# A change to a kernel

A Trainium2 kernel in raw Bass. Each change is traced through the code before it is run; then its result is given, and at the end why.

## The inputs

The reference program's inputs, by name, type and shape:

~~~text
L0_attn_x: float32 [2, 1024, 256]
L0_attn_Wq: float32 [256, 2048]
L0_attn_Wk: float32 [256, 512]
L0_attn_Wv: float32 [256, 512]
L0_attn_Wo: float32 [2048, 256]
L0_attn_head_scale: float32 [1, 16, 1, 1]
L0_ffn_gamma: float32 [256]
L0_ffn_beta: float32 [256]
L0_ffn_mu: float32 [256, 16, 128]
L0_ffn_scale: float32 [1]
L0_ffn_W1: float32 [16, 256, 64]
L0_ffn_b1: float32 [16, 64]
L0_ffn_W2: float32 [16, 64, 256]
L0_ffn_b2: float32 [16, 256]
~~~

## The kernel

This version passes the check below. Parts that the changes do not touch are left out, as marked.

~~~python
from collections import Counter
from contextlib import ExitStack
import concourse.bass as bass
import numpy as np
from concourse import mybir
F32 = mybir.dt.float32
F32R = mybir.dt.float32r
BF16 = mybir.dt.bfloat16
ALU = mybir.AluOpType
ACT = mybir.ActivationFunctionType
AX_X = mybir.AxisListType.X
P = 128
BANK = 512
# ... lines 14 to 16 left out
PARTS = ((0, 0), (0, 1), (1, 0))
def plan_attention(sequences, heads, groups):
    plan, deferred, later = [], [], []
    total, share = sequences * heads, heads // groups
    tiles = [(w, p) for w in range(4) for p in range(w + 1)]
    flow = [(H, w, p) for H in range(total) for w, p in tiles]
    def settle():
        plan.extend(deferred)
        deferred[:] = later
        later.clear()
# ... lines 27 to 32 left out
        plan.extend([(kind, H) for kind in ("load_o", "scale_out", "out_hi", "out_lo")])
# ... lines 34 to 38 left out
    def top(H, i):
        plan.extend([("scores", H, i), ("max", H, i)])
        deferred.append(("exp", H, i))
    def weigh(H, w, p):
        plan.append(("weigh", H, w, p))
        if p == w:
            deferred.extend([("invert", H, w), ("mixed_hi", H, w), ("mixed_lo", H, w)])
    def output(H, *ws):
        plan.extend([("output", H, w) for w in ws])
        plan.extend([("add_output", H, w) for w in ws])
# ... lines 49 to 117 left out
    for step, (H, w, p) in enumerate(flow):
        n = step % len(tiles)
        following, ahead = H + 1 < total, H + 2 < total
# ... lines 121 to 183 left out
def attend(shared, gamma_d, beta_d, row_scale_d, nc, y_sb, slot_vectors, mu_loaded, mu_d, x_d, wq_d, wk_d, wv_d, wo_d, head_scale_d, cos_d, sin_d, ident_d, hidden_d):
    B, N, D = x_d.shape
    DH = P
    HEADS = wq_d.shape[1] // DH
    GROUPS = wk_d.shape[1] // DH
    SHARE = HEADS // GROUPS
    TILES = N // P
    KT = D // P
# ... lines 192 to 194 left out
    E, S = mu_d.shape[1:]
    plan = plan_attention(B, HEADS, GROUPS)
    kinds, at = {}, {}
    for item in plan:
        at[item] = kinds.get(item[0], 0)
        kinds[item[0]] = at[item] + 1
    def count(kind, *which):
        return at[(kind, *which)] + 1
# ... lines 203 to 208 left out
    for item in plan:
# ... lines 210 to 226 left out
    with ExitStack() as ctx:
        def sb(name, shape, dt=F32):
            return ctx.enter_context(nc.sbuf_tensor(name, shape, dt))
        def psum(name, shape, dt=F32):
            return ctx.enter_context(nc.psum_tensor(name, shape, dt))
        def sem(name):
            return ctx.enter_context(nc.semaphore(name))
        xT = (shared["xT"], sb("xT_1", [P, 2, KT, N], F32R))
        rows, units, ident, gamma, beta = (
# ... lines 236 to 256 left out
        hidden = sb("hidden", [P, N])
# ... lines 258 to 272 left out
        ring = psum("ring", [P, 4 * BANK])
        turned = psum("turned", [P, 2, BANK])
        mix = psum("mix", [P, 2, BANK])
        done = {kind: sem(f"{kind}_done") for kind in kinds}
# ... lines 277 to 496 left out
        def _(act):
# ... lines 498 to 500 left out
            for kind, *which in plan:
# ... lines 502 to 593 left out
                if kind == "exp":
# ... lines 595 to 602 left out
                    nc.scalar.activation(dst, tile, ACT.Exp,
                                         bias=neg_max[:, H % 2, i:i + 1], scale=-1.0, accum_out=row_sum[:, H % 2, i:i + 1]
                                         ).then_inc(done[kind], 1)
                if kind == "copy_a":
                    tile = tuple(which)
                    n, slot = flow_at[tile], slot_at[tile]
# ... lines 609 to 612 left out
                if kind == "exps_hi":
                    tile = tuple(which)
                    n, slot = flow_at[tile], slot_at[tile]
# ... lines 616 to 627 left out
        def _(dve):
# ... lines 629 to 632 left out
            def step(instruction):
                instruction.then_inc(dve_step, 1)
                steps[0] += 1
            def settle():
                dve.wait_ge(dve_step, steps[0])
            def variances():
                return mean_var[:, :, 1:2].rearrange("p t a -> p (t a)")
            for kind, *which in plan:
# ... lines 641 to 688 left out
                    nc.vector.tensor_tensor(xT[0][:, 1, :, cols], ring_cols(("turn_unit", j), 0, BANK).rearrange("p (c n) -> p c n", c=KT),
                                            xT[0][:, 0, :, cols].bitcast(F32), ALU.subtract).then_inc(done[kind], 1)
# ... lines 691 to 733 left out
                if kind == "copy_b":
                    tile = tuple(which)
                    n, slot = flow_at[tile], slot_at[tile]
# ... lines 737 to 740 left out
                if kind == "exps_lo":
                    tile = tuple(which)
                    n, slot = flow_at[tile], slot_at[tile]
# ... lines 744 to 751 left out
                if kind == "add_output":
# ... lines 753 to 756 left out
                    for t in range(2):
                        i = 2 * w + t
                        y_row = y_sb[:, H // HEADS * TILES + i, :]
                        last = nc.vector.scalar_tensor_tensor(y_row, ring_cols(("output", H, w), t * D, D), inv_sum[:, H % 2, i:i + 1],
                                                              y_row, ALU.mult, ALU.add)
                    last.then_inc(done[kind], 1)
        @block.gpsimd
        def _(pool):
# ... lines 765 to 768 left out
            for kind, *which in plan:
# ... lines 770 to 850 left out
                if kind == "rope_lo":
                    dst = kT[:, n % 2] if who == "k" else qT[:, n % QUERIES]
                    pool.wait_ge(done["rope_hi"], count("rope_hi", who, n))
                    nc.gpsimd.tensor_tensor(dst[:, 1, :], part, dst[:, 0, :].bitcast(F32), ALU.subtract).then_inc(done[kind], 1)
def plan_experts(sequences, experts, tiles):
    plan = []
    total, pairs = sequences * experts, tiles // 2
    units = total // 4
    def put(*items):
        plan.extend(items)
    def moments(b, ts):
        put(*[("stats", b, t) for t in ts])
# ... lines 863 to 879 stand in the diff
        if s in (0, 1, 2, 3):
            moments(1, (2 * s, 2 * s + 1))
        if s == 4:
            deviations(1)
        if s in (5, 6, 7, 8):
            put(("centre", 1, s - 5), ("gamma", 1, s - 5), ("beta", 1, s - 5))
        if s in (7, 8, 9, 10):
# ... lines 887 to 957 stand in the diff
    _, E, S = mu_d.shape
    with ExitStack() as keep:
        def stay(name, shape, dt=F32):
            return keep.enter_context(nc.sbuf_tensor(name, shape, dt))
        shared = {"xT": stay("xT", [P, 2, D // P, N], F32R), "rows": stay("rows", [P, N // P, D]), "units": stay("units", [P, 2, D]),
# ... lines 963 to 966 left out
def experts(nc, shared, y_sb, raw_mu, mu_loaded, mu_d, w1_d, b1_d, w2_d, b2_d, out_d):
    B, N, D = out_d.shape
    _, E, S = mu_d.shape
    H = w1_d.shape[2]
    TILES = N // P
    KT = D // P
    ES = E * S
# ... lines 974 to 980 stand in the diff
    for item in plan:
        at[item] = kinds.get(item[0], 0)
# ... lines 983 to 990 stand in the diff
    turned_at = {item: n for n, item in enumerate(turned_fills)}
    with ExitStack() as ctx:
        def sb(name, shape, dt=F32):
            return ctx.enter_context(nc.sbuf_tensor(f"ffn_{name}", shape, dt))
        def psum(name, shape, dt=F32):
# ... lines 996 to 1012 stand in the diff
        w2_sb = sb("w2_sb", [P, UNIT, D])
        run = sb("run", [P, N])
        peak_wide = sb("peak_wide", [P, N])
# ... lines 1016 to 1025 left out
        offset_1 = sb("offset_1", [P, B, TILES])
        offset_12 = sb("offset_12", [P, B, TILES])
        row_scale = sb("row_scale", [P, B, TILES])
# ... lines 1029 to 1035 stand in the diff
        ring = psum("ring2", [P, N])
        turned = psum("turned2", [P, 2, BANK])
        small = psum("small", [P, 2, BANK])
        spread_ps = psum("spread", [P, 2, BANK])
        done = {kind: sem(f"{kind}_done") for kind in kinds}
        consts_loaded, w1_loaded, w2_loaded, bias_ones_ready, slot_ones_ready = (
# ... lines 1042 to 1056 stand in the diff
            return small[:, small_at[item] % 2, :]
        def turned_at_item(item):
            return turned[:, turned_at[item] % 2, :]
        block = ctx.enter_context(nc.Block())
# ... lines 1061 to 1087 stand in the diff
            passes = [(c, a, m) for c in range(KT) for a, m in PARTS]
            def free_small(item):
                n = small_at[item]
                if n >= 2:
# ... lines 1092 to 1111 stand in the diff
                        first, half = which
                        widened = "widened_b" if half else "widened_a"
                        pe.wait_ge(done[widened], first + 1)
            for item in plan:
                kind, *which = item
                if kind == "turn_unit":
                    b, j = which
                    pe.wait_ge(done["later_unit"], j + 1)
                    free_turned(item)
                    for t in range(2):
                        for c in range(KT):
                            last = nc.tensor.transpose(turned_at_item(item)[:, (2 * c + t) * P:(2 * c + t + 1) * P],
                                                       units_at(b, j)[:, t, c * P:(c + 1) * P], ident[:, :])
# ... lines 1125 to 1142 stand in the diff
                if kind == "turn":
                    g, half = which
                    pe.wait_ge(done["exp"], g + 1)
                    free_turned(item)
                    for t in range(4):
# ... lines 1148 to 1174 stand in the diff
                        for c in range(KT):
                            last = nc.tensor.matmul(small_at_item(item)[0:H, k * S:(k + 1) * S], w1_sb[:, c, k, :],
                                                    gathered[:, c, k, :], start=c == 0, stop=c == KT - 1)
                    last.then_inc(done[kind], 1)
                if kind == "output":
                    v, pair = which
# ... lines 1181 to 1188 left out
                if kind == "peaks":
                    v, half = which
                    pe.wait_ge(done["run"], (v + 1) * UNIT)
# ... lines 1192 to 1196 left out
                if kind == "wide":
# ... lines 1198 to 1200 left out
                    for t in range(4):
                        last = nc.tensor.transpose(turned_at_item(item)[:, t * P:(t + 1) * P],
                                                   peak[:, v % 2, 4 * half + t:4 * half + t + 1].broadcast_to([P, P]), ident[:, :])
                    last.then_inc(done[kind], 1)
# ... lines 1205 to 1226 stand in the diff
                    act.wait_ge(done[before], count(before, b))
                    nc.scalar.activation(std[:, b, :], spread_sq[:, b, :], ACT.Sqrt).then_inc(done[kind], 1)
                if kind == "std_3":
                    (b,) = which
                    act.wait_ge(done["vary_3"], b + 1)
                    nc.scalar.activation(std[:, b, :], spread_sq[:, b, :], ACT.Sqrt).then_inc(done[kind], 1)
# ... lines 1233 to 1240 stand in the diff
                            act.wait_ge(done[kind], 2 * count(kind, *which))
                        nc.scalar.activation(flat(y_row(b, t)), flat(y_row(b, t)), ACT.Identity, bias=offset_1[:, b, t:t + 1],
                                             scale=inv_1[:, b, t:t + 1]).then_inc(normal_done, 1)
                if kind == "later_unit":
                    b, j = which
                    act.wait_ge(done["inv_length"], 1)
                    if j >= 2:
                        act.wait_ge(done["turn_unit"], count("turn_unit", b, j - 2))
# ... lines 1249 to 1261 left out
                if kind == "length":
                    (b,) = which
                    act.wait_ge(done["squares"], count("squares", b, TILES // 2 - 1))
                    nc.scalar.activation(std[:, b, :], squared[:, b, :], ACT.Sqrt).then_inc(done[kind], 1)
                if kind == "unit_hi":
                    b, j = which
                    act.wait_ge(done["turn_unit"], count("turn_unit", b, j))
                    act.wait_ge(done["logits"], b * E)
# ... lines 1270 to 1272 left out
                if kind == "exp":
                    (g,) = which
                    act.wait_ge(done["top"], g + 1)
# ... lines 1276 to 1282 stand in the diff
                    (g,) = which
# ... lines 1284 to 1293 stand in the diff
                    (v,) = which
                    act.wait_ge(done["hidden"], v + 1)
                    act.wait_ge(consts_loaded, 16)
                    if v:
                        act.wait_ge(done["output"], count("output", v - 1, 1))
                    for k in range(UNIT):
                        e = v % PER * UNIT + k
                        last = nc.scalar.activation(hidden[0:H, k, :], small_at_item(("hidden", v))[0:H, k * S:(k + 1) * S], ACT.Gelu,
                                                    bias=b1_sb[:, e:e + 1])
# ... lines 1303 to 1307 left out
                if kind == "widened_a":
                    (v,) = which
                    act.wait_ge(done["wide"], count("wide", v, 0))
                    if v:
                        act.wait_ge(done["shift"], v * UNIT)
# ... lines 1313 to 1320 stand in the diff
            def step(instruction):
                instruction.then_inc(dve_step, 1)
# ... lines 1323 to 1329 stand in the diff
                settle()
                step(nc.vector.bn_aggr(mean_var[:, b, t, :], bn[:, t % 2, :]))
            def variances(b):
# ... lines 1333 to 1342 stand in the diff
                if kind == "vary":
                    (b,) = which
                    settle()
# ... lines 1346 to 1380 left out
                    nc.vector.tensor_tensor(rowsT[:, 1, :, cols], turned_at_item(("turn_unit", b, j)).rearrange("p (c n) -> p c n", c=KT),
                                            rowsT[:, 0, :, cols].bitcast(F32), ALU.subtract).then_inc(done[kind], 1)
                if kind == "top":
                    (g,) = which
                    dve.wait_ge(done["logits"], g + 1)
                    if g >= 2:
                        dve.wait_ge(done["exp"], g - 1)
# ... lines 1388 to 1390 left out
                    nc.vector.tensor_scalar(one, one, inv_mu[:, g % E:g % E + 1], None, ALU.mult).then_inc(done[kind], 1)
                if kind == "run":
                    (g,) = which
                    dve.wait_ge(done["keep"], g + 1)
                    if g % UNIT == 0 and g:
                        dve.wait_ge(done["peaks"], count("peaks", g // UNIT - 1, 1))
                    one = kept(g // UNIT, g % UNIT)
                    if g % E == 0:
                        nc.vector.tensor_copy(run[:, :], one).then_inc(done[kind], 1)
# ... lines 1400 to 1435 stand in the diff
                    if v >= 2:
                        dve.wait_ge(done["wide"], count("wide", v - 2, 1))
# ... lines 1438 to 1440 left out
                if kind == "fade":
# ... lines 1442 to 1445 left out
                    nc.vector.tensor_tensor(fade[:, v % 2, :], peak[:, 1 - v % 2, :], peak[:, v % 2, :], ALU.subtract).then_inc(done[kind], 1)
                if kind == "widened_b":
                    (v,) = which
                    dve.wait_ge(done["wide"], count("wide", v, 1))
                    if v:
                        dve.wait_ge(done["shift"], v * UNIT)
                    nc.vector.tensor_copy(peak_wide[:, BANK:N], turned_at_item(("wide", v, 1))).then_inc(done[kind], 1)
# ... lines 1453 to 1473 left out
                if kind == "vary_3":
                    (b,) = which
                    weight = mixed[:, :, D:D + 1].rearrange("p t a -> p (t a)")
# ... lines 1477 to 1484 left out
                if kind == "inv_3":
                    (b,) = which
                    dve.wait_ge(done["std_3"], b + 1)
                    step(nc.vector.reciprocal(inv_1[:, b, :], std[:, b, :]))
                    settle()
                    nc.vector.tensor_tensor(inv_1[:, b, :], inv_1[:, b, :], inv_2[:, b, :], ALU.mult).then_inc(done[kind], 1)
                if kind == "normal_3":
                    b, half = which
                    dve.wait_ge(done["inv_3"], b + 1)
# ... lines 1494 to 1497 left out
        @block.gpsimd
        def _(pool):
# ... lines 1500 to 1508 stand in the diff
                    if kind == "beta":
                        pool.wait_ge(done["gamma"], count("gamma", b, j))
# ... lines 1511 to 1517 left out
                if kind == "shift":
                    v, k = which
                    pool.wait_ge(done["widened_a"], v + 1)
                    pool.wait_ge(done["widened_b"], v + 1)
                    pool.wait_ge(done["keep"], v * UNIT + k + 1)
                    nc.gpsimd.tensor_tensor(kept(v, k), kept(v, k), peak_wide[:, :], ALU.subtract).then_inc(done[kind], 1)
# ... lines 1524 to 1535 left out
def program(nc, x, wq, wk, wv, wo, head_scale, gamma, beta, mu, scale, w1, b1, w2, b2, cos, sin, ident, hidden, out):
    B, N, D = x.shape
    with (nc.sbuf_tensor("y_sb", [P, B * N // P, D], F32) as y_sb,
          nc.sbuf_tensor("exps_and_mu", [P, D // P, mu.shape[1] * mu.shape[2]], F32) as exps, nc.semaphore("mu_loaded") as mu_loaded):
# ... lines 1540 to 1562 left out
~~~

## The check

Each version is built for the chip and then run in the instruction-level simulator with its race detector on. The run must end, and the outputs must be finite and agree with the reference within bounds. A version can fail by a data race, a semaphore race, a deadlock, NaN or inf, wrong values, a read of memory that it has not written, or a refusal by the build. The simulator fills memory that was never written with NaN and refuses most reads of bytes that still belong to an earlier tile. The race detector takes semaphore waits and drains, with what follows from them, as order. Queue order serves between TensorE's matmuls and transposes, except in the row-tile case below; on another engine it does not order a compute instruction's write after an earlier compute instruction's read, whatever the distance. It also counts as data races, when nothing orders them, two engines on one PSUM bank and 32-partition quadrant, reads included; two matmuls from different row tiles of one tiling mode into one bank and quadrant; and two Pool instructions in which different Q7 cores both read or both write the same 16 partitions, the cores being counted from each operand's start partition. A wait on an engine's compute instruction covers its earlier compute instructions. Most reads of SBUF or PSUM bytes last written under another tensor's name are refused, padding included.

## Change 1, to the kernel above

~~~diff
--- before.py
+++ after.py
@@ -863,17 +863,29 @@
     def deviations(b):
         put(*[(kind, b) for kind in ("vary", "std_1", "inv_1", "std_2", "inv_2", "offsets")])
     def output(v, pair):
-        put(("output", v, pair), ("slot", v, pair))
+        put(("output", v, pair), ("slot_hi", v, pair), ("slot_lo", v, pair))
     def spread(v, ts):
         if 0 <= v < units:
             for t in ts:
                 put(("spread", v, t), ("combine", v, t))
                 if v % 4 == 3:
                     put(("finish", v // 4, t), ("stats_3", v // 4, t))
-    def weigh(v, k):
-        put(("weight", v, k))
+    def split_weights(v, ks):
+        put(*[("weight_hi", v, k) for k in ks])
+        put(*[("weight_lo_last" if v == units - 1 and k % 2 else "weight_lo", v, k) for k in ks])
+    def gather(pair):
+        put(("wide_inverse", pair), ("inverse_taken", pair), ("gather", pair), ("gathered", pair))
     def last_norm(b):
-        put(("vary_3", b), ("std_3", b), ("inv_3", b), ("normal_3", b, 0), ("normal_3", b, 1))
+        put(("vary_3", b), ("std_3", b), ("inv_3", b), ("normal_3", b, 0), ("normal_3", b, 1), ("store", b, 0), ("store", b, 1))
+    def split_mu(g):
+        if g < total:
+            put(("mu_hi", g), ("mu_lo", g))
+    def split_rows(b):
+        put(("rows_hi", b, 0), ("rows_lo", b, 0), ("rows_hi", b, 1), ("rows_lo", b, 1))
+    def turn_units(b, js):
+        put(*[("turn_unit", b, j) for j in js])
+        put(*[("unit_hi", b, j) for j in js])
+        put(*[("unit_lo", b, j) for j in js])
     def early(s):
         if sequences == 1:
             return
@@ -887,71 +899,73 @@
             put(("squares", 1, s - 7))
         if s == 11:
             put(("length", 1), ("inv_length", 1))
-        if s == 13:
+        if s == 12:
             put(("later_unit", 1, 0), ("later_unit", 1, 1))
-        if s == 14:
-            put(("turn_unit", 1, 0), ("unit_hi", 1, 0), ("turn_unit", 1, 1), ("unit_hi", 1, 1))
-            put(("unit_lo", 1, 0), ("unit_lo", 1, 1), ("later_unit", 1, 2), ("later_unit", 1, 3))
-    put(("mu_hi", 0), ("mu_lo_first",), ("mu_hi", 1), ("mu_lo", 1))
-    put(("logits", 0), ("top", 0), ("exp", 0), ("keep", 0), ("run", 0))
-    for i in range(2, 5):
-        put(("mu_hi", i), ("mu_lo", i))
-    for s in range(total + 9):
+        if s == 16:
+            split_rows(1)
+    put(("mu_hi", 0), ("mu_lo", 0), ("mu_hi", 1), ("mu_lo", 1))
+    put(("logits", 0), ("top", 0), ("exp", 0), ("keep", 0), ("run", 0), ("inverse", 0))
+    split_mu(2)
+    split_rows(0)
+    for s in range(total + 3):
         u, j = divmod(s, 4)
         v = u - 1
-        live, ahead, behind = s < total, s + 1 < total, 0 < s <= total
+        live, ahead = s < total, s + 1 < total
         ripe = 0 <= v < units
-        if behind:
-            put(("gather", s - 1), ("gathered", s - 1))
+        change = s == experts - 1 and sequences > 1
         if j == 3 and live:
             put(("peaks", u, 0), ("peaks", u, 1), ("peak", u, 0), ("peak", u, 1))
             if u % 4:
                 put(("fade", u), ("faded", u))
-        if j == 3:
-            spread(v, (2, 3))
         if live:
             for half in range(2):
-                put(("turn", s, half), ("turned", s, half))
+                put(("turn", s, half), ("turned_hi", s, half), ("turned_lo", s, half))
+        if change:
+            gather(s // 2)
+        if j == 1 and ripe:
+            split_weights(v, (0, 1))
+        if ahead:
+            put(("logits", s + 1), ("top", s + 1))
+        if s == experts - 2 and sequences > 1:
+            turn_units(1, (0, 1))
+            put(("later_unit", 1, 2), ("later_unit", 1, 3))
+        if ripe and j == 0:
+            put(("hidden", v))
+        if ripe and j == 1:
+            output(v, 0)
+            output(v, 1)
+        if j == 3 and live:
+            put(("wide", u, 0), ("widened_a", u), ("wide", u, 1), ("widened_b", u))
+            put(*[("shift_last" if not ahead and k % 2 else "shift", u, k) for k in range(4)])
+        if ahead:
+            put(("exp", s + 1), ("keep", s + 1))
+        if j == 2:
+            spread(v, (0, 1))
+        if j == 0:
+            spread(v - 1, (4, 5))
+        if ahead:
+            put(("run", s + 1), ("inverse", s + 1))
+        if j == 2:
+            spread(v, (2, 3))
         if j == 0:
             spread(v - 1, (6, 7))
-            if v >= 1 and (v - 1) % 4 == 3 and v - 1 < units:
+            if (v - 1) % 4 == 3 and 0 < v - 1 < units:
                 last_norm((v - 1) // 4)
-        if s == 15 and sequences > 1:
-            put(("turn_unit", 1, 2), ("unit_hi", 1, 2), ("turn_unit", 1, 3), ("unit_hi", 1, 3), ("unit_lo", 1, 2), ("unit_lo", 1, 3))
-        if ripe and j == 2:
-            output(v, 1)
-        if behind and j in (0, 3):
-            put(("turn_gathered", s - 1), ("take", s - 1))
-        if ripe and not ahead and j == 0:
+        if s == experts - 2 and sequences > 1:
+            turn_units(1, (2, 3))
+        if j in (1, 3) and live and not change:
+            gather(s // 2)
+        if ripe and j == 0:
             put(*[("weight", v, k) for k in range(4)])
-        if ripe and ahead and j == 1:
-            weigh(v, 1)
-        if ripe and ahead and j == 2:
-            weigh(v, 3)
-        if ahead:
-            put(("logits", s + 1), ("top", s + 1))
-        if behind and j in (1, 2):
-            put(("turn_gathered", s - 1), ("take", s - 1))
-        if ripe and j == 0:
-            put(("hidden", v))
-        if ahead:
-            put(("exp", s + 1), ("keep", s + 1), ("run", s + 1))
-        if ripe and j == 0:
             put(("gelu", v))
-            if ahead:
-                weigh(v, 0)
         if ripe and j == 1:
-            output(v, 0)
-            if ahead:
-                weigh(v, 2)
-        if j == 3 and live:
-            put(("wide", u, 0), ("widened_a", u), ("wide", u, 1), ("widened_b", u))
-            put(*[("shift", u, k) for k in range(4)])
-        if j == 2:
-            spread(v, (0, 1))
-        if j == 3:
-            spread(v, (4, 5))
+            split_weights(v, (2, 3))
+        if s + 4 < total:
+            put(("mu_load", s + 4))
+        split_mu(s + 3)
         early(s)
+    spread(units - 1, (4, 5, 6, 7))
+    last_norm(sequences - 1)
     return plan
 def soft_experts(nc, y_sb, raw_mu, mu_loaded, gamma_d, beta_d, mu_d, scale_d, w1_d, b1_d, w2_d, b2_d, ident_d, out_d):
     B, N, D = out_d.shape
@@ -974,7 +988,7 @@
     UNIT = 4
     UNITS = B * E // UNIT
     PER = E // UNIT
-    WIDE = D + 1
+    WIDE = D + 2
     assert S == P and KT == 2 and E == 16 and TILES == 8
     plan = plan_experts(B, E, TILES)
     kinds, at = {}, {}
@@ -983,8 +997,8 @@
         kinds[item[0]] = at[item] + 1
     def count(kind, *which):
         return at[(kind, *which)] + 1
-    SMALL = ("gather", "turn_gathered", "hidden", "output")
-    TURNED = ("turn", "turn_unit", "peaks", "wide")
+    SMALL = ("gather", "hidden", "output")
+    TURNED = ("turn", "turn_unit", "peaks", "wide", "wide_inverse")
     small_fills = [item for item in plan if item[0] in SMALL]
     small_at = {item: n for n, item in enumerate(small_fills)}
     turned_fills = [item for item in plan if item[0] in TURNED]
@@ -996,17 +1010,19 @@
             return ctx.enter_context(nc.psum_tensor(f"ffn_{name}", shape, dt))
         def sem(name):
             return ctx.enter_context(nc.semaphore(f"ffn_{name}"))
-        mu = sb("mu", [P, 2, KT, ES], F32R)
+        mu = sb("mu", [P, 3, 2, KT, S], F32R)
+        mu_next = sb("mu_next", [P, 2, KT, S])
         ident, gamma, beta, scale, inv_mu = (shared[name] for name in ("ident", "gamma", "beta", "scale", "inv_mu"))
         rowsT = shared["xT"]
-        rows = (shared["rows"], sb("rows_1", [P, TILES, D]))
+        rows = shared["rows"]
+        row_parts = sb("row_parts", [P, 2, TILES, D], F32R)
         kept_0 = sb("kept_0", [P, UNIT, N])
         kept_1 = raw_mu[:, :, :].rearrange("p c n -> p (c n)").rearrange("p (k n) -> p k n", k=UNIT)
-        kept_2 = sb("kept_2", [P, UNIT, N])
-        slots = sb("slots", [P, UNIT, WIDE])
-        dispatch = sb("dispatch", [P, TILES, S])
+        weights = sb("weights", [P, 2, UNIT, N], F32R)
+        slots = sb("slots", [P, 2, UNIT, WIDE], F32R)
+        dispatch = sb("dispatch", [P, 2, TILES, 2, S], F32R)
         exps = sb("exps", [P, N])
-        scaled = sb("scaled", [P, 2, D])
+        inverse_wide = sb("inverse_wide", [P, 2, S])
         gathered = sb("gathered", [P, KT, UNIT, S])
         hidden = sb("hidden_h", [P, UNIT, S])
         w1_sb = sb("w1_sb", [P, KT, UNIT, H])
@@ -1029,7 +1045,7 @@
         squared = sb("squared", [P, B, TILES])
         neg_max = sb("neg_max2", [P, 2])
         total = sb("total", [P, 2])
-        inv_total = sb("inv_total", [P, 2])
+        inv_total = sb("inv_total", [P, 4])
         peak = sb("peak", [P, 2, TILES])
         fade = sb("fade", [P, 2, TILES])
         inv_mix = sb("inv_mix", [P, TILES])
@@ -1042,15 +1058,15 @@
             sem("consts2_loaded"), sem("w1_loaded"), sem("w2_loaded"), sem("bias_ones_ready"), sem("slot_ones_ready"))
         dve_step, stored, normal_done = sem("dve_step2"), sem("stored"), sem("later_normal_done")
         def kept(v, k):
-            return (kept_0, kept_1, kept_2)[v % 3][:, k, :]
-        def chunk(i):
-            return slice(0, S) if i == 0 else slice(S, UNIT * S) if i == 1 else slice((i - 1) * BANK, i * BANK)
+            return (kept_1 if v % 2 else kept_0)[:, k, :]
+        def mu_of(g):
+            return raw_mu[:, :, g * S:(g + 1) * S] if g < UNIT else mu_next[:, g % 2]
         def y_row(b, t, n=1):
             return y_sb[:, b * TILES + t:b * TILES + t + n, :]
         def flat(tile):
             return tile.rearrange("p t d -> p (t d)")
         def rows_at(b, j):
-            return rows[b][:, 2 * j:2 * j + 2, :]
+            return rows[:, 2 * j:2 * j + 2, :]
         def units_at(b, j):
             return later[:, j % 2]
         def small_at_item(item):
@@ -1061,27 +1077,33 @@
         @block.sync
         def _(sp):
             sp.dma_start(b1_sb[:, :], b1_d.rearrange("e h -> h e"), allow_slow_non_contiguous=True).then_inc(consts_loaded, 16)
-            def load_weights(v):
+            def load_w1(v):
                 e = v % PER * UNIT
-                if v:
-                    sp.wait_ge(done["hidden"], v)
                 for c in range(KT):
                     sp.dma_start(w1_sb[:, c], w1_d[e:e + UNIT, c * P:(c + 1) * P, :].rearrange("e p h -> p e h")).then_inc(w1_loaded, 16)
-                if v:
-                    sp.wait_ge(done["output"], count("output", v - 1, 1))
+            def load_w2(v):
+                e = v % PER * UNIT
                 sp.dma_start(w2_sb[0:H], w2_d[e:e + UNIT].rearrange("e h d -> h e d")).then_inc(w2_loaded, 16)
                 sp.dma_start(w2_sb[H:H + 1], b2_d[e:e + UNIT].rearrange("(a e) d -> a e d", a=1)).then_inc(w2_loaded, 16)
-            def store(b):
-                for half in range(2):
+            load_w1(0)
+            load_w2(0)
+            for kind, *which in plan:
+                if kind == "mu_load":
+                    (g,) = which
+                    if g >= UNIT + 2:
+                        sp.wait_ge(done["mu_lo"], g - 1)
+                    sp.dma_start(mu_next[:, g % 2], mu_d.rearrange("(c p) e s -> p c e s", p=P)[:, :, g % E, :]).then_inc(done[kind], 16)
+                if kind == "hidden" and which[0] + 1 < UNITS:
+                    sp.wait_ge(done["hidden"], which[0] + 1)
+                    load_w1(which[0] + 1)
+                if kind == "output" and which[1] and which[0] + 1 < UNITS:
+                    sp.wait_ge(done["output"], count("output", *which))
+                    load_w2(which[0] + 1)
+                if kind == "store":
+                    b, half = which
                     sp.wait_ge(done["normal_3"], 2 * b + half + 1)
                     sp.dma_start(out_d[b].rearrange("(t p) d -> p t d", p=P)[:, 4 * half:4 * half + 4, :],
                                  y_sb[:, b * TILES + 4 * half:b * TILES + 4 * half + 4, :]).then_inc(stored, 16)
-            load_weights(0)
-            for v in range(1, UNITS):
-                load_weights(v)
-                if v % PER == 2 and v > PER:
-                    store(v // PER - 1)
-            store(B - 1)
             sp.wait_ge(stored, 2 * 16 * B)
         @block.tensor
         def _(pe):
@@ -1092,20 +1114,20 @@
                     kind, *which = small_fills[n - 2]
                     if kind == "gather":
                         pe.wait_ge(done["gathered"], count("gathered", *which))
-                    if kind == "turn_gathered":
-                        pe.wait_ge(done["take"], count("take", *which))
                     if kind == "hidden":
                         pe.wait_ge(done["gelu"], count("gelu", *which))
                     if kind == "output":
-                        pe.wait_ge(done["slot"], count("slot", *which))
+                        pe.wait_ge(done["slot_lo"], count("slot_lo", *which))
             def free_turned(item):
                 n = turned_at[item]
                 if n >= 2:
                     kind, *which = turned_fills[n - 2]
                     if kind == "turn":
-                        pe.wait_ge(done["turned"], count("turned", *which))
+                        pe.wait_ge(done["turned_lo"], count("turned_lo", *which))
                     if kind == "turn_unit":
                         pe.wait_ge(done["unit_lo"], count("unit_lo", *which))
+                    if kind == "wide_inverse":
+                        pe.wait_ge(done["inverse_taken"], count("inverse_taken", *which))
                     if kind == "peaks":
                         pe.wait_ge(done["peak"], count("peak", *which))
                     if kind == "wide":
@@ -1125,18 +1147,14 @@
                     last.then_inc(done[kind], 1)
                 if kind == "logits":
                     (g,) = which
-                    e = g % E
                     if g == E:
                         pe.wait_ge(done["unit_lo"], TILES // 2)
-                    if g == 0:
-                        pe.wait_ge(done["mu_lo_first"], 1)
-                    if g == 1 or g < E and e and e % UNIT == 0:
-                        pe.wait_ge(done["mu_lo"], e // UNIT + 1)
+                    pe.wait_ge(done["mu_lo"], g + 1)
                     if g:
                         pe.wait_ge(done["keep"], g)
                     for half in range(N // BANK):
                         for n, (c, a, m) in enumerate(passes):
-                            last = nc.tensor.matmul(ring[:, half * BANK:(half + 1) * BANK], mu[:, a, c, e * S:(e + 1) * S],
+                            last = nc.tensor.matmul(ring[:, half * BANK:(half + 1) * BANK], mu[:, g % 3, a, c, :],
                                                     rowsT[:, m, c, half * BANK:(half + 1) * BANK],
                                                     start=n == 0, stop=n == len(passes) - 1)
                     last.then_inc(done[kind], 1)
@@ -1148,27 +1166,30 @@
                         last = nc.tensor.transpose(turned_at_item(item)[:, t * P:(t + 1) * P],
                                                    exps[:, (4 * half + t) * P:(4 * half + t + 1) * P], ident[:, :])
                     last.then_inc(done[kind], 1)
+                if kind == "wide_inverse":
+                    (pair,) = which
+                    pe.wait_ge(done["inverse"], 2 * pair + 2)
+                    free_turned(item)
+                    for k in range(2):
+                        at_k = (2 * pair + k) % 4
+                        last = nc.tensor.transpose(turned_at_item(item)[:, k * S:(k + 1) * S],
+                                                   inv_total[:, at_k:at_k + 1].broadcast_to([P, P]), ident[:, :])
+                    last.then_inc(done[kind], 1)
                 if kind == "gather":
-                    (g,) = which
-                    pe.wait_ge(done["turned"], count("turned", g, 1))
-                    if g == E:
-                        pe.wait_ge(done["squares"], TILES // 2)
-                    free_small(item)
-                    for t in range(TILES):
-                        last = nc.tensor.matmul(small_at_item(item)[:, 0:D], dispatch[:, t, :], rows[g // E][:, t, :],
-                                                start=t == 0, stop=t == TILES - 1)
-                    last.then_inc(done[kind], 1)
-                if kind == "turn_gathered":
-                    (g,) = which
-                    pe.wait_ge(done["gathered"], g + 1)
+                    (pair,) = which
+                    pe.wait_ge(done["turned_lo"], count("turned_lo", 2 * pair + 1, 1))
+                    pe.wait_ge(done["rows_lo"], count("rows_lo", 2 * pair // E, 1))
                     free_small(item)
                     for c in range(KT):
-                        last = nc.tensor.transpose(small_at_item(item)[:, c * S:(c + 1) * S], scaled[:, g % 2, c * P:(c + 1) * P],
-                                                   ident[:, :])
+                        for t in range(TILES):
+                            for k, (a, m) in enumerate(PARTS):
+                                last = nc.tensor.matmul(small_at_item(item)[:, c * 2 * S:(c + 1) * 2 * S], row_parts[:, a, t, c * P:(c + 1) * P],
+                                                        dispatch[:, m, t].rearrange("p k s -> p (k s)"),
+                                                        start=t == 0 and k == 0, stop=t == TILES - 1 and k == 2)
                     last.then_inc(done[kind], 1)
                 if kind == "hidden":
                     (v,) = which
-                    pe.wait_ge(done["take"], (v + 1) * UNIT)
+                    pe.wait_ge(done["gathered"], 2 * v + 2)
                     pe.wait_ge(w1_loaded, (v + 1) * KT * 16)
                     free_small(item)
                     for k in range(UNIT):
@@ -1205,22 +1226,45 @@
                 if kind == "spread":
                     v, t = which
                     if t == 0:
-                        pe.wait_ge(done["weight"], count("weight", v, UNIT - 1))
-                        pe.wait_ge(done["slot"], count("slot", v, 1))
-                        pe.wait_ge(slot_ones_ready, 1)
+                        if v + 1 < UNITS:
+                            pe.wait_ge(done["weight_lo"], count("weight_lo", v, UNIT - 1))
+                        else:
+                            pe.wait_ge(done["weight_lo"], count("weight_lo", v, 2))
+                            pe.wait_ge(done["weight_lo_last"], 2)
+                        pe.wait_ge(done["slot_lo"], count("slot_lo", v, 1))
+                        pe.wait_ge(slot_ones_ready, 2)
                     if count(kind, *which) > 2:
                         pe.wait_ge(done["combine"], count(kind, *which) - 2)
                     for k in range(UNIT):
-                        last = nc.tensor.matmul(spread_ps[:, t % 2, 0:WIDE], kept(v, k)[:, t * P:(t + 1) * P], slots[:, k, :],
-                                                start=k == 0, stop=k == UNIT - 1)
+                        for n, (a, m) in enumerate(PARTS):
+                            last = nc.tensor.matmul(spread_ps[:, t % 2, 0:WIDE], weights[:, a, k, t * P:(t + 1) * P], slots[:, m, k, :],
+                                                    start=k == 0 and n == 0, stop=k == UNIT - 1 and n == 2)
                     last.then_inc(done[kind], 1)
         @block.scalar
         def _(act):
             for item in plan:
                 kind, *which = item
                 if kind == "mu_hi":
-                    (i,) = which
-                    nc.scalar.activation(mu[:, 0, :, chunk(i)], raw_mu[:, :, chunk(i)], ACT.Copy).then_inc(done[kind], 1)
+                    (g,) = which
+                    if g >= UNIT:
+                        act.wait_ge(done["mu_load"], 16 * (g - UNIT + 1))
+                    if g >= 3:
+                        act.wait_ge(done["logits"], g - 2)
+                    nc.scalar.activation(mu[:, g % 3, 0], mu_of(g), ACT.Copy).then_inc(done[kind], 1)
+                if kind == "rows_hi":
+                    b, half = which
+                    if b:
+                        act.wait_ge(done["squares"], TILES // 2)
+                        act.wait_ge(done["gather"], E // 2)
+                    ts = slice(4 * half, 4 * half + 4)
+                    nc.scalar.activation(row_parts[:, 0, ts, :], rows[:, ts, :], ACT.Copy).then_inc(done[kind], 1)
+                if kind == "turned_hi":
+                    g, half = which
+                    act.wait_ge(done["turn"], count("turn", g, half))
+                    if g >= 2:
+                        act.wait_ge(done["gather"], g // 2)
+                    nc.scalar.activation(dispatch[:, 0, 4 * half:4 * half + 4, g % 2, :],
+                                         turned_at_item(("turn", g, half)).rearrange("p (t s) -> p t s", s=S), ACT.Copy).then_inc(done[kind], 1)
                 if kind in ("std_1", "std_2"):
                     (b,) = which
                     before = "vary" if kind == "std_1" else "inv_1"
@@ -1233,8 +1277,9 @@
                 if kind == "centre":
                     b, j = which
                     act.wait_ge(done["offsets"], 1)
+                    act.wait_ge(done["rows_lo"], 2)
                     for t in (2 * j, 2 * j + 1):
-                        nc.scalar.activation(rows[b][:, t, :], flat(y_row(b, t)), ACT.Identity, bias=offset_12[:, b, t:t + 1],
+                        nc.scalar.activation(rows[:, t, :], flat(y_row(b, t)), ACT.Identity, bias=offset_12[:, b, t:t + 1],
                                              scale=inv_12[:, b, t:t + 1]).then_inc(done[kind], 1)
                     for t in (2 * j, 2 * j + 1):
                         if t == 2 * j:
@@ -1276,7 +1321,7 @@
                     if g:
                         act.wait_ge(done["turn"], count("turn", g - 1, 1))
                     if g >= 2:
-                        act.wait_ge(done["gathered"], g - 1)
+                        act.wait_ge(done["inverse"], g - 1)
                     nc.scalar.activation(exps[:, :], ring[:, :], ACT.Exp, bias=neg_max[:, g % 2:g % 2 + 1],
                                          scale=inv_mu[:, g % E:g % E + 1], accum_out=total[:, g % 2:g % 2 + 1]).then_inc(done[kind], 1)
                 if kind == "keep":
@@ -1284,10 +1329,10 @@
                     v, k = divmod(g, UNIT)
                     act.wait_ge(done["exp"], g + 1)
                     if v == 1:
-                        act.wait_ge(done["mu_lo"], 4)
-                        act.wait_ge(done["mu_lo_first"], 1)
-                    if v >= 3:
-                        act.wait_ge(done["spread"], count("spread", v - 3, TILES - 1))
+                        act.wait_ge(done["mu_hi"], UNIT)
+                        act.wait_ge(done["mu_lo"], UNIT)
+                    if v >= 2:
+                        act.wait_ge(done["weight_lo"], count("weight_lo", v - 2, k))
                     nc.scalar.activation(kept(v, k), ring[:, :], ACT.Copy, scale=inv_mu[:, g % E:g % E + 1]
                                          ).then_inc(done[kind], 1)
                 if kind == "gelu":
@@ -1313,8 +1358,15 @@
                     nc.scalar.activation(peak_wide[:, 0:BANK], turned_at_item(("wide", v, 0)), ACT.Copy).then_inc(done[kind], 1)
                 if kind == "weight":
                     v, k = which
-                    act.wait_ge(done["shift"], count("shift", v, k))
+                    shifted = "shift" if ("shift", v, k) in at else "shift_last"
+                    act.wait_ge(done[shifted], count(shifted, v, k))
                     nc.scalar.activation(kept(v, k), kept(v, k), ACT.Exp).then_inc(done[kind], 1)
+                if kind == "weight_hi":
+                    v, k = which
+                    act.wait_ge(done["weight"], count("weight", v, k))
+                    if v:
+                        act.wait_ge(done["spread"], count("spread", v - 1, TILES - 1))
+                    nc.scalar.activation(weights[:, 0, k, :], kept(v, k), ACT.Copy).then_inc(done[kind], 1)
         @block.vector
         def _(dve):
             steps = [0]
@@ -1323,7 +1375,8 @@
                 steps[0] += 1
             def settle():
                 dve.wait_ge(dve_step, steps[0])
-            nc.vector.memset(slots[:, :, D:WIDE], 1.0).then_inc(slot_ones_ready, 1)
+            nc.vector.memset(slots[:, 0, :, D:WIDE].bitcast(F32), 1.0).then_inc(slot_ones_ready, 1)
+            nc.vector.memset(slots[:, 1, :, D:WIDE].bitcast(F32), 0.0).then_inc(slot_ones_ready, 1)
             nc.vector.memset(hidden[H:H + 1, :, :], 1.0).then_inc(bias_ones_ready, 1)
             def moments(source, b, t):
                 step(nc.vector.bn_stats(bn[:, t % 2, :], source))
@@ -1333,10 +1386,6 @@
                 return mean_var[:, b, :, 1:2].rearrange("p t a -> p (t a)")
             for item in plan:
                 kind, *which = item
-                if kind == "mu_lo_first":
-                    dve.wait_ge(done["mu_hi"], 1)
-                    nc.vector.tensor_tensor(mu[:, 1, :, chunk(0)], raw_mu[:, :, chunk(0)], mu[:, 0, :, chunk(0)].bitcast(F32), ALU.subtract
-                                            ).then_inc(done[kind], 1)
                 if kind == "stats":
                     b, t = which
                     moments(flat(y_row(b, t)), b, t)
@@ -1400,36 +1449,62 @@
                     else:
                         dve.wait_ge(done["run"], g)
                         nc.vector.tensor_tensor(run[:, :], run[:, :], one, ALU.max).then_inc(done[kind], 1)
-                if kind == "turned":
+                if kind == "turned_lo":
                     g, half = which
-                    dve.wait_ge(done["turn"], count("turn", g, half))
-                    if g:
-                        dve.wait_ge(done["gather"], g)
-                    nc.vector.tensor_copy(flat(dispatch[:, 4 * half:4 * half + 4, :]), turned_at_item(("turn", g, half))).then_inc(done[kind], 1)
-                if kind == "gathered":
+                    ts = slice(4 * half, 4 * half + 4)
+                    dve.wait_ge(done["turned_hi"], count("turned_hi", g, half))
+                    nc.vector.tensor_tensor(dispatch[:, 1, ts, g % 2, :], turned_at_item(("turn", g, half)).rearrange("p (t s) -> p t s", s=S),
+                                            dispatch[:, 0, ts, g % 2, :].bitcast(F32), ALU.subtract).then_inc(done[kind], 1)
+                if kind == "inverse":
                     (g,) = which
                     dve.wait_ge(done["exp"], g + 1)
-                    step(nc.vector.reciprocal(inv_total[:, g % 2:g % 2 + 1], total[:, g % 2:g % 2 + 1]))
-                    settle()
-                    dve.wait_ge(done["gather"], g + 1)
-                    if g >= 2:
-                        dve.wait_ge(done["turn_gathered"], g - 1)
-                    nc.vector.tensor_scalar(scaled[:, g % 2, :], small_at_item(("gather", g))[:, 0:D], inv_total[:, g % 2:g % 2 + 1], None, ALU.mult
-                                            ).then_inc(done[kind], 1)
-                if kind == "take":
-                    (g,) = which
-                    v, k = divmod(g, UNIT)
-                    dve.wait_ge(done["turn_gathered"], g + 1)
+                    if g >= 4:
+                        dve.wait_ge(done["wide_inverse"], g // 2 - 1)
+                    nc.vector.reciprocal(inv_total[:, g % 4:g % 4 + 1], total[:, g % 2:g % 2 + 1]).then_inc(done[kind], 1)
+                if kind == "inverse_taken":
+                    (pair,) = which
+                    dve.wait_ge(done["wide_inverse"], pair + 1)
+                    if pair:
+                        dve.wait_ge(done["gathered"], pair)
+                    nc.vector.tensor_copy(inverse_wide[:, :, :], turned_at_item(("wide_inverse", pair))[:, 0:2 * S].rearrange("p (k s) -> p k s", k=2)
+                                          ).then_inc(done[kind], 1)
+                if kind == "gathered":
+                    (pair,) = which
+                    v, ks = pair // 2, slice(pair % 2 * 2, pair % 2 * 2 + 2)
+                    dve.wait_ge(done["gather"], pair + 1)
+                    dve.wait_ge(done["inverse_taken"], pair + 1)
                     if v:
                         dve.wait_ge(done["hidden"], v)
-                    nc.vector.tensor_copy(gathered[:, :, k, :], small_at_item(("turn_gathered", g))[:, 0:D].rearrange("p (c n) -> p c n", c=KT)).then_inc(done[kind], 1)
-                if kind == "slot":
+                    for c in range(KT):
+                        last = nc.vector.tensor_tensor(gathered[:, c, ks, :],
+                                                       small_at_item(("gather", pair))[:, c * 2 * S:(c + 1) * 2 * S].rearrange("p (k s) -> p k s", k=2),
+                                                       inverse_wide[:, :, :], ALU.mult)
+                    last.then_inc(done[kind], 1)
+                if kind == "slot_hi":
                     v, pair = which
                     dve.wait_ge(done["output"], count("output", v, pair))
                     if v:
                         dve.wait_ge(done["spread"], count("spread", v - 1, TILES - 1))
-                    nc.vector.tensor_copy(slots[:, 2 * pair:2 * pair + 2, 0:D],
+                    nc.vector.tensor_copy(slots[:, 0, 2 * pair:2 * pair + 2, 0:D],
                                          small_at_item(("output", v, pair)).rearrange("p (k d) -> p k d", k=2)).then_inc(done[kind], 1)
+                if kind == "slot_lo":
+                    v, pair = which
+                    dve.wait_ge(done["slot_hi"], count("slot_hi", v, pair))
+                    ks = slice(2 * pair, 2 * pair + 2)
+                    nc.vector.tensor_tensor(slots[:, 1, ks, 0:D], small_at_item(("output", v, pair)).rearrange("p (k d) -> p k d", k=2),
+                                            slots[:, 0, ks, 0:D].bitcast(F32), ALU.subtract).then_inc(done[kind], 1)
+                if kind == "shift_last":
+                    v, k = which
+                    dve.wait_ge(done["widened_a"], v + 1)
+                    dve.wait_ge(done["widened_b"], v + 1)
+                    dve.wait_ge(done["keep"], v * UNIT + k + 1)
+                    dve.wait_ge(done["run"], v * UNIT + k + 1)
+                    nc.vector.tensor_tensor(kept(v, k), kept(v, k), peak_wide[:, :], ALU.subtract).then_inc(done[kind], 1)
+                if kind == "weight_lo_last":
+                    v, k = which
+                    dve.wait_ge(done["weight_hi"], count("weight_hi", v, k))
+                    nc.vector.tensor_tensor(weights[:, 1, k, :], kept(v, k), weights[:, 0, k, :].bitcast(F32), ALU.subtract
+                                            ).then_inc(done[kind], 1)
                 if kind == "peak":
                     v, half = which
                     dve.wait_ge(done["peaks"], count("peaks", v, half))
@@ -1500,9 +1575,19 @@
             for item in plan:
                 kind, *which = item
                 if kind == "mu_lo":
-                    (i,) = which
-                    pool.wait_ge(done["mu_hi"], i + 1)
-                    nc.gpsimd.tensor_tensor(mu[:, 1, :, chunk(i)], raw_mu[:, :, chunk(i)], mu[:, 0, :, chunk(i)].bitcast(F32), ALU.subtract
+                    (g,) = which
+                    pool.wait_ge(done["mu_hi"], g + 1)
+                    nc.gpsimd.tensor_tensor(mu[:, g % 3, 1], mu_of(g), mu[:, g % 3, 0].bitcast(F32), ALU.subtract).then_inc(done[kind], 1)
+                if kind == "rows_lo":
+                    b, half = which
+                    pool.wait_ge(done["rows_hi"], count("rows_hi", b, half))
+                    ts = slice(4 * half, 4 * half + 4)
+                    nc.gpsimd.tensor_tensor(row_parts[:, 1, ts, :], rows[:, ts, :], row_parts[:, 0, ts, :].bitcast(F32), ALU.subtract
+                                            ).then_inc(done[kind], 1)
+                if kind == "weight_lo":
+                    v, k = which
+                    pool.wait_ge(done["weight_hi"], count("weight_hi", v, k))
+                    nc.gpsimd.tensor_tensor(weights[:, 1, k, :], kept(v, k), weights[:, 0, k, :].bitcast(F32), ALU.subtract
                                             ).then_inc(done[kind], 1)
                 if kind in ("gamma", "beta"):
                     b, j = which
~~~

### Trace

1. Diff inventory, in order.
 - Plan helpers: `slot` splits into `slot_hi`/`slot_lo`; `split_weights`, `gather(pair)`, `split_mu`, `split_rows`, `turn_units` and store items are new.
 - The loop is reordered and ends at `total + 3`.
 - `WIDE` becomes 258; the small ring loses `turn_gathered`; the turned ring gains `wide_inverse`.
 - Buffers: `mu` becomes 3 slots, `mu_next` 2 slots, one `rows`, new `row_parts`, `weights`, `inverse_wide`; `slots` and `dispatch` are doubled; `kept_2` is gone; `inv_total` becomes 4 wide.
 - SP walks the plan: `mu_load`, weight loads, stores.
 - PE: new waits, `wide_inverse`, transposed `gather`, three-pass `spread`.
 - ACT: `mu_hi`, `rows_hi`, `turned_hi`, `weight_hi`. DVE: the lo halves, `inverse`, `gathered`, the `_last` kinds. Pool: `mu_lo`, `rows_lo`, `weight_lo`.
 Values: B=2, E=16, total 32, UNITS 8.

2. Does any wait name a later plan item? `mu_hi(3)` at s=0 needs `logits >= 1`, put earlier. `mu_load(g)` at s=g-4 needs `mu_lo` of g-2, put at s=g-5. `logits(16)` needs 4 `unit_lo`, all put at s=14. `unit_hi(1,0)` needs 16 logits, and logits(15) stands before it at s=14. `gather(7)` at s=15 needs `inverse(15)`, put at s=14. `keep(8)` at s=7 needs `weight_lo(0,0)`, put at s=5. Store (0,0) at s=20 follows its `normal_3`. The printed waits all point back, so no cycle appears.

3. Small ring: gather0, gather1, hidden0, output(0,0), output(0,1), gather2, gather3, and so on. hidden0 waits for `gathered` of pair 0, output(0,1) for gelu 0, and gather2 for `slot_lo(0,0)`. Each reader is the last reader of its bank. In a gather bank, c=1 starts after c=0 has finished, in disjoint columns; the Trainium skill's PSUM page states that `first_mm` clears bits, not data, so c=0 survives.

4. Turned ring: ACT reads in `turned_hi`, then DVE reads after `dve.wait_ge(done["turned_hi"], ...)`, and `free_turned` waits for `turned_lo`. `wide_inverse` is released by `inverse_taken`. ACT and DVE never share a bank unordered there.

5. Dispatch reuse: `turned_hi(2)` waits `gather >= 1`, `turned_hi(16)` waits `gather >= 8`, and gather(7) is put at s=15. Slots g%2 are then free. The DVE half follows `turned_hi`.

6. `rows` is now single. May `centre` overwrite batch 0's rows early? `act.wait_ge(done["rows_lo"], 2)` covers both Pool reads, which themselves waited for ACT's own reads. Batch 1's `rows_hi` waits for four squares and eight gathers, so `row_parts` is free. Gather pair 8 waits `count("rows_lo", 1, 1)` = 4. The left-out readers of rows are not judged.

7. Kept buffers: unit v reuses v-2. `keep` waits `weight_lo(v-2,k)`, which follows `weight_hi`, `weight`, `shift`. For the raw_mu overlay at v=1, `mu_hi >= 4` and `mu_lo >= 4` close the reads of g 0 to 3. The one name raw_mu stays.

8. `weights` and `slots` are single. `weight_hi(1,0)` at s=9 waits spread(0,7), put at s=8; `slot_hi` has the same wait. Last unit: `weight_lo` holds k=0 and 2, `weight_lo_last` k=1 and 3; spread(7,0) waits for both kinds. `shift_last` likewise splits unit 7 only, and `weight` picks the right name. `widened` waits at most `shift >= 28`, all ordinary shifts of units 0 to 6.

9. `inverse(4)` rewrites column 0 of `inv_total` after `wide_inverse >= 1`, pair 0. `exp(g)` waits `inverse >= g-1`, so `total` is safe. `inverse_taken` waits for the previous `gathered`. `hidden(v)` waits `gathered >= 2v+2`, and the next unit's `gathered` waits `hidden >= v+1`.

10. Space: removed 32768+8192+16384+4096+4112+2048 = 67600 bytes per partition; added 6144+2048+16384+32768+8256+16384+1024 = 83008. Growth is about 15.4 KB. The total cannot be formed from the printed lines; roughly 12 KB left under 208 KiB is a guess.

11. Operands: SBUF inputs start at partition 0, Pool touches only SBUF, and each DVE subtraction has at most one PSUM input. Matmuls pair F32R with F32R. The memsets fill `slots` columns 256 and 257 through a F32 bitcast; how the builder treats that view is not printed.

12. SP weight loads: `load_w1` posts two DMAs of 16 each, and PE waits `(v + 1) * KT * 16`, the whole sum of everything issued; the next load waits for `hidden`, which itself waited for that sum. No partial total is waited for. `stored` is awaited only at 64.

13. `mu_load`: each load does `.then_inc(done[kind], 16)` on a single semaphore. By hand: `mu_load(4)` at s=0 and `mu_load(5)` at s=1 both skip `if g >= UNIT + 2`, since 4 and 5 are below 6. No other SP item stands between them; the first `hidden` is at s=4. Both are issued back to back and are in flight together. ACT's `mu_hi(4)` waits `16 * (4 - 4 + 1)` = 16, and `mu_hi(5)` waits 32.

14. Can the 16 be met by the wrong increments? Issue order on SP is not completion order. The Trainium skill's DMA page says each participating engine posts its own +1, completion is not FIFO per issuing engine, and with two DMAs in flight on one semaphore a wait for the first can be filled by early parts of the second. So 16 can be a mix of loads 4 and 5, and `mu_hi(4)` may read an incomplete `mu_next[:, 0]`.

15. Does a later wait restore it? `mu_load(6)` waits `mu_lo >= 5`, which rests on `mu_hi(4)` and its wait for 16; nothing orders load 5 before load 6's issue. Then loads 5 and 6 share the semaphore while `mu_hi(5)` waits for 32. The pattern recurs on every load up to g=31. The two slots protect the bytes against overwriting, not the identity of the increments.

16. Weighing: plan order, PSUM rings and buffer reuse close on printed waits. The one open place is `done["mu_load"]`: two outstanding DMAs and a wait for a partial total. The unordered increments exist on every schedule, and they come before any wrong value that might follow; the same fault also leaves a data race on `mu_next`, but the ambiguous wait is its root. The forecast is a semaphore race at `mu_hi(4)`; the doubt is whether the detector takes same-queue DMA increments as ordered.

Verdict before the run: it fails with a semaphore race (chance of passing: 24 in 100).

### Result

The version failed with a semaphore race.

~~~text
SemaphoreRace: Activation (I-17181) waits for semaphore $195 ffn_mu_load_done >= 16, which can be met by SP (I-14078) (incremented it to 16) and also by SP (I-14079) (incremented it to 32): on hardware the wait may pass after either.
~~~

## Trying a fix

Steps 13 and 14 found this: the waited 16 is `mu_hi(4)`'s, I-14078 is likely load 4, I-14079 load 5. Each load must be issued only after all earlier `mu_load` increments arrive. A wait in SP's `mu_load` branch supplies that for every g, without new semaphores or counts.

~~~diff
--- before.py
+++ after.py
@@ -1091,4 +1091,6 @@
                 if kind == "mu_load":
                     (g,) = which
+                    if g > UNIT:
+                        sp.wait_ge(done["mu_load"], 16 * (g - UNIT))
                     if g >= UNIT + 2:
                         sp.wait_ge(done["mu_lo"], g - 1)
~~~

Load 5 is issued only after 16 has arrived, load 6 after 32, and so on to load 31 after 432. Every uncounted increment then follows the counted ones, so each `mu_hi` wait is unambiguous. SP waits only for a DMA it already issued, so no cycle arises, and no space is added. `w1_loaded` and `stored` are awaited at whole sums. The remaining risk is a second race in left-out lines that the first stop hid. Chance of passing: 77 in 100.

The patched version passed the check.

The run confirms that one mu load in flight at a time clears the race, and no hidden second fault showed; the patched version was not run on a chip. This is a cure, but it gives up the overlap of two mu loads, and SP's later weight loads and stores also stand behind the new wait. "Each load must be issued only after all earlier `mu_load` increments arrive" holds for one shared semaphore with a `mu_hi` wait for each load's 16; a semaphore per slot would also do.

## Why change 1 failed

The deciding rule comes from the DMA page of the Trainium skill: a wait for a partial total on a semaphore that in-flight DMAs share does not identify which one landed. Before the change no `mu_load` existed: the mu parts were made from the resident `raw_mu`, so nothing was streamed through two slots. On hardware `mu_hi(4)` could read stale bytes of `mu_next[:, 0]`.

The trace in hindsight. The forecast was right. Steps 13 and 14 decided it, and both hold. The printed lines correct two others. Step 1's "doubled" is wrong for `dispatch`, which goes from `[P, TILES, S]` to `[P, 2, TILES, 2, S]`, four times the size, as the 4096 and 16384 of step 10 have it. Step 11's "Matmuls pair F32R with F32R" holds for `logits`, `gather` and `spread`, while `hidden` pairs `w1_sb` with `gathered`, both F32. The recount agrees: 67600 bytes removed and 83008 added (leaving out the 8 bytes by which `inv_total` grows and the 32 by which `mixed` grows), `stored` awaited at 64 for B = 2, 28 ordinary shifts in units 0 to 6.

Three steps lean on unprinted lines: step 4's "never share a bank unordered" (several readers of the turned ring), step 10's "roughly 12 KB" (a guess, as the total cannot be formed) and step 12's "No partial total is waited for" as regards w2.

The result settles step 16's doubt: increments from one SP queue were not taken as ordered. The patched version keeps the `bitcast(F32)` memsets and the space growth, so both were accepted. The possible data race on `mu_next` was not reported; the patched waits remove it.

To carry over. When a change streams loads through two slots, count how many DMAs can be in flight on each semaphore, at the first trips, where the slot wait is skipped, and at the later ones, where it rests only on the load two before. If a wait asks for less than all they can add, and the uncounted increments do not follow the counted ones, it does not show that the intended load has landed.
